# Rebalancing the first FFN's ACT, DVE and PE work: negated top-k maximum on ACT, direct Gelu for the first two activation tiles, earlier bias matmul, and a shifted attention head schedule

A Trainium2 kernel in raw Bass, reviewed for correctness before it was run.

## The reference

~~~python
import numpy as np
import jax
import jax.numpy as jnp
def _softmax(x, axis=-1):
    return jax.nn.softmax(x, axis=axis)
def _gelu(x):
    return jax.nn.gelu(x, approximate=True)
def _silu(x):
    return jax.nn.silu(x)
def _sigmoid(x):
    return jax.nn.sigmoid(x)
def _layernorm(x, axis=-1, eps=1e-05):
    m = jnp.mean(x, axis=axis, keepdims=True)
    v = jnp.var(x, axis=axis, keepdims=True)
    return (x - m) / jnp.sqrt(v + eps)
def _scatter_add(tgt, idx, src, axis=0):
    return tgt.at[idx].add(src)
def _segment_sum(src, seg, n):
    return jax.ops.segment_sum(src, seg, n)
kernel_name = 'mk_hybrid_d1_jaxref_r4_0a2a10'
def setup_inputs(seed: int=0):
    np.random.seed(seed)
    _w = jnp.asarray
    def _L0_attn_a_setup():
        import jax, jax.numpy as jnp
        import numpy as np
        B, T, D_IN, D = (16, 512, 256, 256)
        LN_EPS = 1e-05
        def _lru_forward(x, W_in, b_in, params_log, W_mid, b_mid, w1_w, w1_b, w2_w, w2_b, ln_g, ln_b):
            u = jnp.einsum('btd,edh->ebth', x, W_in) + b_in[:, None, None, :]
            in_r, in_i, o = (u[0], u[1], u[2])
            p = jnp.exp(params_log)
            nu, theta, gamma = (p[0], p[1], p[2])
            lam = jnp.exp(jax.lax.complex(-nu, theta))
            uc = jax.lax.complex(gamma * in_r, gamma * in_i)
            f = jnp.broadcast_to(lam, uc.shape)
            def combine(a, b):
                fa, ua = a
                fb, ub = b
                return (fa * fb, fb * ua + ub)
            _, h = jax.lax.associative_scan(combine, (f, uc), axis=1)
            hidden = jnp.concatenate([h[:, -1, :].real, h[:, -1, :].imag], axis=-1)[None]
            hri = jnp.stack([h.real, h.imag])
            out2 = jnp.einsum('ebtd,edh->ebth', hri, W_mid) + b_mid[:, None, None, :]
            out = out2[0] - out2[1] + o
            y = jax.nn.gelu(out @ w1_w + w1_b, approximate=False)
            y = y @ w2_w + w2_b + out
            mean = jnp.mean(y, axis=-1, keepdims=True)
            var = jnp.var(y, axis=-1, keepdims=True)
            y = (y - mean) * jax.lax.rsqrt(var + LN_EPS) * ln_g + ln_b
            return (y, hidden)
        def _reference_tuple_inner(x, W_in, b_in, params_log, W_mid, b_mid, w1_w, w1_b, w2_w, w2_b, ln_g, ln_b):
            return _lru_forward(x, W_in, b_in, params_log, W_mid, b_mid, w1_w, w1_b, w2_w, w2_b, ln_g, ln_b)
        key = jax.random.key(seed)
        ks = jax.random.split(key, 13)
        s_in = 1.0 / np.sqrt(D_IN)
        s_d = 1.0 / np.sqrt(D)
        x = jax.random.normal(ks[0], (B, T, D_IN), jnp.float32)
        W_in = jax.random.uniform(ks[1], (3, D_IN, D), jnp.float32, -s_in, s_in)
        b_in = jax.random.uniform(ks[2], (3, D), jnp.float32, -s_in, s_in)
        r_min, r_max = (0.9, 0.999)
        u1 = jax.random.uniform(ks[3], (D,), jnp.float32)
        u2 = jax.random.uniform(ks[4], (D,), jnp.float32)
        nu_log = jnp.log(-0.5 * jnp.log(u1 * (r_max ** 2 - r_min ** 2) + r_min ** 2))
        theta_log = jnp.log(u2 * 2.0 * np.pi)
        lam_abs = jnp.exp(-jnp.exp(nu_log))
        gamma_log = jnp.log(jnp.sqrt(1.0 - lam_abs ** 2))
        params_log = jnp.stack([nu_log, theta_log, gamma_log])
        W_mid = jax.random.uniform(ks[5], (2, D, D), jnp.float32, -s_d, s_d)
        b_mid = jax.random.uniform(ks[6], (2, D), jnp.float32, -s_d, s_d)
        w1_w = jax.random.uniform(ks[7], (D, D), jnp.float32, -s_d, s_d)
        w1_b = jax.random.uniform(ks[8], (D,), jnp.float32, -s_d, s_d)
        w2_w = jax.random.uniform(ks[9], (D, D), jnp.float32, -s_d, s_d)
        w2_b = jax.random.uniform(ks[10], (D,), jnp.float32, -s_d, s_d)
        ln_g = jnp.ones((D,), jnp.float32)
        ln_b = jnp.zeros((D,), jnp.float32)
        return {'x': x, 'W_in': W_in, 'b_in': b_in, 'params_log': params_log, 'W_mid': W_mid, 'b_mid': b_mid, 'w1_w': w1_w, 'w1_b': w1_b, 'w2_w': w2_w, 'w2_b': w2_b, 'ln_g': ln_g, 'ln_b': ln_b}
    _L0_attn_a_in = _L0_attn_a_setup()
    def _L0_attn_b_setup():
        import jax, jax.numpy as jnp
        import numpy as np
        B, T = (4, 512)
        D_MODEL = 256
        N_HEADS = 8
        HEAD_DIM = 64
        KV_LRANK = 64
        def _orthogonalize_per_head(w):
            chunks = w.reshape(N_HEADS, HEAD_DIM, D_MODEL)
            def ns(m):
                A = m @ m.T
                Bm = 1.5 * jnp.eye(HEAD_DIM, dtype=m.dtype) - 0.5 * A
                return Bm @ m
            return jax.vmap(ns)(chunks).reshape(w.shape)
        key = jax.random.key(seed)
        ks = jax.random.split(key, 6)
        def lin(k, out_dim, in_dim):
            bound = 1.0 / np.sqrt(in_dim)
            return jax.random.uniform(k, (out_dim, in_dim), jnp.float32, -bound, bound)
        Wq = _orthogonalize_per_head(lin(ks[0], N_HEADS * HEAD_DIM, D_MODEL))
        return {'x': jax.random.normal(ks[1], (B, T, D_MODEL), jnp.float32), 'Wq': Wq, 'Wkv_down': lin(ks[2], KV_LRANK, D_MODEL), 'Wk_up': lin(ks[3], N_HEADS * HEAD_DIM, KV_LRANK), 'Wv_up': lin(ks[4], N_HEADS * HEAD_DIM, KV_LRANK), 'Wo': lin(ks[5], D_MODEL, N_HEADS * HEAD_DIM)}
    _L0_attn_b_in = _L0_attn_b_setup()
    def _L0_ffn_setup():
        import jax, jax.numpy as jnp
        import numpy as np
        B, L, C1, C2, K, K_IN = (4, 256, 256, 256, 32, 32)
        BN_EPS = 1e-05
        def _gated_bottleneck(x2d, conv_w, conv_b, gamma, beta, lin_w, lin_b):
            n = x2d.shape[0]
            g = conv_w.shape[0]
            xc = jnp.einsum('ngf,gf->ng', x2d.reshape(n, g, 4), conv_w) + conv_b
            mean = jnp.mean(xc, axis=0)
            var = jnp.mean((xc - mean) ** 2, axis=0)
            xn = (xc - mean) * jax.lax.rsqrt(var + BN_EPS) * gamma + beta
            xa = jax.nn.gelu(xn, approximate=False)
            return xa @ lin_w.T + lin_b
        key = jax.random.key(seed)
        ks = jax.random.split(key, 8)
        g = C1 // 4
        w_std = (2.0 / C2) ** 0.5
        lin_std = (1.0 / g) ** 0.5
        return {'x': jax.random.normal(ks[0], (B, L, C1), jnp.float32), 'weight': jax.random.normal(ks[1], (C1, C2), jnp.float32) * w_std, 'bias': jnp.zeros((C2,), jnp.float32), 'so_conv_w': jax.random.normal(ks[2], (g, 4), jnp.float32) * 0.5, 'so_conv_b': jnp.zeros((g,), jnp.float32), 'so_gamma': jnp.ones((g,), jnp.float32), 'so_beta': jnp.zeros((g,), jnp.float32), 'so_lin_w': jax.random.normal(ks[3], (C2, g), jnp.float32) * lin_std, 'so_lin_b': jnp.zeros((C2,), jnp.float32), 'si_conv_w': jax.random.normal(ks[4], (g, 4), jnp.float32) * 0.5, 'si_conv_b': jnp.zeros((g,), jnp.float32), 'si_gamma': jnp.ones((g,), jnp.float32), 'si_beta': jnp.zeros((g,), jnp.float32), 'si_lin_w': jax.random.normal(ks[5], (C1, g), jnp.float32) * lin_std, 'si_lin_b': jnp.zeros((C1,), jnp.float32)}
    _L0_ffn_in = _L0_ffn_setup()
    _d = {'L0_attn_a_x': _L0_attn_a_in['x'], 'L0_attn_a_W_in': _L0_attn_a_in['W_in'], 'L0_attn_a_b_in': _L0_attn_a_in['b_in'], 'L0_attn_a_params_log': _L0_attn_a_in['params_log'], 'L0_attn_a_W_mid': _L0_attn_a_in['W_mid'], 'L0_attn_a_b_mid': _L0_attn_a_in['b_mid'], 'L0_attn_a_w1_w': _L0_attn_a_in['w1_w'], 'L0_attn_a_w1_b': _L0_attn_a_in['w1_b'], 'L0_attn_a_w2_w': _L0_attn_a_in['w2_w'], 'L0_attn_a_w2_b': _L0_attn_a_in['w2_b'], 'L0_attn_a_ln_g': _L0_attn_a_in['ln_g'], 'L0_attn_a_ln_b': _L0_attn_a_in['ln_b'], 'L0_attn_b_Wq': _L0_attn_b_in['Wq'], 'L0_attn_b_Wkv_down': _L0_attn_b_in['Wkv_down'], 'L0_attn_b_Wk_up': _L0_attn_b_in['Wk_up'], 'L0_attn_b_Wv_up': _L0_attn_b_in['Wv_up'], 'L0_attn_b_Wo': _L0_attn_b_in['Wo'], 'L0_ffn_weight': _L0_ffn_in['weight'], 'L0_ffn_bias': _L0_ffn_in['bias'], 'L0_ffn_so_conv_w': _L0_ffn_in['so_conv_w'], 'L0_ffn_so_conv_b': _L0_ffn_in['so_conv_b'], 'L0_ffn_so_gamma': _L0_ffn_in['so_gamma'], 'L0_ffn_so_beta': _L0_ffn_in['so_beta'], 'L0_ffn_so_lin_w': _L0_ffn_in['so_lin_w'], 'L0_ffn_so_lin_b': _L0_ffn_in['so_lin_b'], 'L0_ffn_si_conv_w': _L0_ffn_in['si_conv_w'], 'L0_ffn_si_conv_b': _L0_ffn_in['si_conv_b'], 'L0_ffn_si_gamma': _L0_ffn_in['si_gamma'], 'L0_ffn_si_beta': _L0_ffn_in['si_beta'], 'L0_ffn_si_lin_w': _L0_ffn_in['si_lin_w'], 'L0_ffn_si_lin_b': _L0_ffn_in['si_lin_b']}
    _x0 = _d['L0_attn_a_x']
    _d['L0_attn_a_x'] = jax.random.normal(jax.random.fold_in(jax.random.key(seed), 1), (4, 1024, 256), dtype=_x0.dtype)
    del _x0
    return _d
def reference(L0_attn_a_x, L0_attn_a_W_in, L0_attn_a_b_in, L0_attn_a_params_log, L0_attn_a_W_mid, L0_attn_a_b_mid, L0_attn_a_w1_w, L0_attn_a_w1_b, L0_attn_a_w2_w, L0_attn_a_w2_b, L0_attn_a_ln_g, L0_attn_a_ln_b, L0_attn_b_Wq, L0_attn_b_Wkv_down, L0_attn_b_Wk_up, L0_attn_b_Wv_up, L0_attn_b_Wo, L0_ffn_weight, L0_ffn_bias, L0_ffn_so_conv_w, L0_ffn_so_conv_b, L0_ffn_so_gamma, L0_ffn_so_beta, L0_ffn_so_lin_w, L0_ffn_so_lin_b, L0_ffn_si_conv_w, L0_ffn_si_conv_b, L0_ffn_si_gamma, L0_ffn_si_beta, L0_ffn_si_lin_w, L0_ffn_si_lin_b):
    def _L0_attn_a_ref(x, W_in, b_in, params_log, W_mid, b_mid, w1_w, w1_b, w2_w, w2_b, ln_g, ln_b):
        import jax, jax.numpy as jnp
        import numpy as np
        B, T, D_IN, D = (16, 512, 256, 256)
        LN_EPS = 1e-05
        def _lru_forward(x, W_in, b_in, params_log, W_mid, b_mid, w1_w, w1_b, w2_w, w2_b, ln_g, ln_b):
            u = jnp.einsum('btd,edh->ebth', x, W_in) + b_in[:, None, None, :]
            in_r, in_i, o = (u[0], u[1], u[2])
            p = jnp.exp(params_log)
            nu, theta, gamma = (p[0], p[1], p[2])
            lam = jnp.exp(jax.lax.complex(-nu, theta))
            uc = jax.lax.complex(gamma * in_r, gamma * in_i)
            f = jnp.broadcast_to(lam, uc.shape)
            def combine(a, b):
                fa, ua = a
                fb, ub = b
                return (fa * fb, fb * ua + ub)
            _, h = jax.lax.associative_scan(combine, (f, uc), axis=1)
            hidden = jnp.concatenate([h[:, -1, :].real, h[:, -1, :].imag], axis=-1)[None]
            hri = jnp.stack([h.real, h.imag])
            out2 = jnp.einsum('ebtd,edh->ebth', hri, W_mid) + b_mid[:, None, None, :]
            out = out2[0] - out2[1] + o
            y = jax.nn.gelu(out @ w1_w + w1_b, approximate=False)
            y = y @ w2_w + w2_b + out
            mean = jnp.mean(y, axis=-1, keepdims=True)
            var = jnp.var(y, axis=-1, keepdims=True)
            y = (y - mean) * jax.lax.rsqrt(var + LN_EPS) * ln_g + ln_b
            return (y, hidden)
        def _reference_tuple_inner(x, W_in, b_in, params_log, W_mid, b_mid, w1_w, w1_b, w2_w, w2_b, ln_g, ln_b):
            return _lru_forward(x, W_in, b_in, params_log, W_mid, b_mid, w1_w, w1_b, w2_w, w2_b, ln_g, ln_b)
        return _reference_tuple_inner(x, W_in, b_in, params_log, W_mid, b_mid, w1_w, w1_b, w2_w, w2_b, ln_g, ln_b)[0]
    def _L0_attn_b_ref(x, Wq, Wkv_down, Wk_up, Wv_up, Wo):
        import jax, jax.numpy as jnp
        import numpy as np
        B, T = (4, 512)
        D_MODEL = 256
        N_HEADS = 8
        HEAD_DIM = 64
        KV_LRANK = 64
        def _orthogonalize_per_head(w):
            chunks = w.reshape(N_HEADS, HEAD_DIM, D_MODEL)
            def ns(m):
                A = m @ m.T
                Bm = 1.5 * jnp.eye(HEAD_DIM, dtype=m.dtype) - 0.5 * A
                return Bm @ m
            return jax.vmap(ns)(chunks).reshape(w.shape)
        b, t, _ = x.shape
        q = (x @ Wq.T).reshape(b, t, N_HEADS, HEAD_DIM)
        kv_latent = x @ Wkv_down.T
        k = (kv_latent @ Wk_up.T).reshape(b, t, N_HEADS, HEAD_DIM)
        v = (kv_latent @ Wv_up.T).reshape(b, t, N_HEADS, HEAD_DIM)
        scale = HEAD_DIM ** (-0.5)
        scores = jnp.einsum('bqhd,bkhd->bhqk', q, k) * scale
        attn = jax.nn.softmax(scores, axis=-1)
        out = jnp.einsum('bhqk,bkhd->bqhd', attn, v)
        out = out.reshape(b, t, N_HEADS * HEAD_DIM)
        return out @ Wo.T
    def _L0_ffn_ref(x, weight, bias, so_conv_w, so_conv_b, so_gamma, so_beta, so_lin_w, so_lin_b, si_conv_w, si_conv_b, si_gamma, si_beta, si_lin_w, si_lin_b):
        import jax, jax.numpy as jnp
        import numpy as np
        B, L, C1, C2, K, K_IN = (4, 256, 256, 256, 32, 32)
        BN_EPS = 1e-05
        def _gated_bottleneck(x2d, conv_w, conv_b, gamma, beta, lin_w, lin_b):
            n = x2d.shape[0]
            g = conv_w.shape[0]
            xc = jnp.einsum('ngf,gf->ng', x2d.reshape(n, g, 4), conv_w) + conv_b
            mean = jnp.mean(xc, axis=0)
            var = jnp.mean((xc - mean) ** 2, axis=0)
            xn = (xc - mean) * jax.lax.rsqrt(var + BN_EPS) * gamma + beta
            xa = jax.nn.gelu(xn, approximate=False)
            return xa @ lin_w.T + lin_b
        b, l, c1 = x.shape
        c2 = weight.shape[1]
        x2d = x.reshape(b * l, c1)
        bi = jnp.arange(b)[:, None, None]
        li = jnp.arange(l)[None, :, None]
        score_out = jax.nn.softmax(_gated_bottleneck(x2d, so_conv_w, so_conv_b, so_gamma, so_beta, so_lin_w, so_lin_b).reshape(b, l, c2), axis=-1)
        s_v_out, s_i_out = jax.lax.top_k(score_out, K)
        full = jnp.einsum('blc,co->blo', x, weight)
        out_k = jnp.take_along_axis(full, s_i_out, axis=-1) * s_v_out
        out_branch = jnp.zeros((b, l, c2), x.dtype).at[bi, li, s_i_out].add(out_k)
        score_in = jax.nn.softmax(_gated_bottleneck(x2d, si_conv_w, si_conv_b, si_gamma, si_beta, si_lin_w, si_lin_b).reshape(b, l, c1), axis=-1)
        s_v_in, s_i_in = jax.lax.top_k(score_in, K_IN)
        x_gated = jnp.take_along_axis(x, s_i_in, axis=-1) * s_v_in
        x_sparse = jnp.zeros((b, l, c1), x.dtype).at[bi, li, s_i_in].add(x_gated)
        in_branch = jnp.einsum('blc,co->blo', x_sparse, weight)
        return out_branch + in_branch + bias
    x = L0_attn_a_x
    x = x + _L0_attn_a_ref(_layernorm(x, axis=-1), L0_attn_a_W_in, L0_attn_a_b_in, L0_attn_a_params_log, L0_attn_a_W_mid, L0_attn_a_b_mid, L0_attn_a_w1_w, L0_attn_a_w1_b, L0_attn_a_w2_w, L0_attn_a_w2_b, L0_attn_a_ln_g, L0_attn_a_ln_b)
    x = x + _L0_ffn_ref(_layernorm(x, axis=-1), L0_ffn_weight, L0_ffn_bias, L0_ffn_so_conv_w, L0_ffn_so_conv_b, L0_ffn_so_gamma, L0_ffn_so_beta, L0_ffn_so_lin_w, L0_ffn_so_lin_b, L0_ffn_si_conv_w, L0_ffn_si_conv_b, L0_ffn_si_gamma, L0_ffn_si_beta, L0_ffn_si_lin_w, L0_ffn_si_lin_b)
    x = x + _L0_attn_b_ref(_layernorm(x, axis=-1), L0_attn_b_Wq, L0_attn_b_Wkv_down, L0_attn_b_Wk_up, L0_attn_b_Wv_up, L0_attn_b_Wo)
    x = x + _L0_ffn_ref(_layernorm(x, axis=-1), L0_ffn_weight, L0_ffn_bias, L0_ffn_so_conv_w, L0_ffn_so_conv_b, L0_ffn_so_gamma, L0_ffn_so_beta, L0_ffn_so_lin_w, L0_ffn_so_lin_b, L0_ffn_si_conv_w, L0_ffn_si_conv_b, L0_ffn_si_gamma, L0_ffn_si_beta, L0_ffn_si_lin_w, L0_ffn_si_lin_b)
    return x
_drawn_inputs = setup_inputs
def setup_inputs(seed=0):
    import zlib
    import numpy as np
    out = dict(_drawn_inputs(seed))
    spreads = {'L0_attn_a_ln_g': (1.0, 0.2),
     'L0_attn_a_ln_b': (0.0, 0.1),
     'L0_ffn_bias': (0.0, 0.1),
     'L0_ffn_so_conv_b': (0.0, 0.8),
     'L0_ffn_so_gamma': (1.0, 0.6),
     'L0_ffn_so_beta': (0.0, 0.8),
     'L0_ffn_so_lin_b': (0.0, 0.8),
     'L0_ffn_si_conv_b': (0.0, 0.8),
     'L0_ffn_si_gamma': (1.0, 0.6),
     'L0_ffn_si_beta': (0.0, 0.8),
     'L0_ffn_si_lin_b': (0.0, 0.8)}
    factors = {'L0_attn_a_w1_b': 5.363,
     'L0_attn_b_Wq': 8.0,
     'L0_attn_b_Wkv_down': 2.775,
     'L0_attn_b_Wk_up': 8.0,
     'L0_attn_b_Wv_up': 2.68,
     'L0_ffn_weight': 5.251,
     'L0_ffn_so_conv_w': 8.0,
     'L0_ffn_so_lin_w': 8.0,
     'L0_ffn_si_conv_w': 8.0,
     'L0_ffn_si_lin_w': 8.0}
    for name, (base, spread) in spreads.items():
        noise = np.random.default_rng([zlib.crc32(name.encode()), seed]).standard_normal(out[name].shape)
        drawn = base * np.exp(spread * noise) if base else spread * noise
        out[name] = jnp.asarray(drawn.astype(out[name].dtype))
    for name, factor in factors.items():
        out[name] = (out[name] * factor).astype(out[name].dtype)
    return out
~~~

## The kernel before

This version passed the check below.

Parts that the change does not touch are left out, as marked.

~~~python
import math
from contextlib import ExitStack
import concourse.bass as bass
from concourse import mybir
F32 = mybir.dt.float32
F16 = mybir.dt.float16
BF16 = mybir.dt.bfloat16
ALU = mybir.AluOpType
ACT = mybir.ActivationFunctionType
X = mybir.AxisListType.X
P = 128
ROWS = 4096
D = 256
KB2 = D // P
CH = 512
NCH = ROWS // CH
TPC = CH // P
NT = ROWS // P
BATCH = 4
TIME = ROWS // BATCH
NH = 8
HD = 64
TOPK = 32
ROUNDS = TOPK // 8
EPS = 1e-5
PI = 3.141592653589793
ROUND_MAGIC = 1.5 * 2.0 ** 23
TWO_PI_HI = 6.28125
TWO_PI_LO = 2.0 * PI - TWO_PI_HI
TAKEN = -3.0e38
M_UNIT = 64.0
SM_SCALE = HD ** -0.5
P_SHIFT = 8 * math.log(2.0) / SM_SCALE
RING = TIME // P
GROUP = 4
GROUPS = NH // 2
Q_RING = 4
B_IN, P_LOG, B_MID, W1B, W2B = 0, 6, 12, 16, 18
def hybrid_block_kernel(nc, x_in, W_in, b_in, params_log, W_mid, b_mid, w1_w, w1_b, w2_w, w2_b,
# ... lines 40 to 43 left out
    with ctx:
        def sb(name, shape, dt=F32):
            return ctx.enter_context(nc.sbuf_tensor(name, shape, dt))
        def sem(name):
            return ctx.enter_context(nc.semaphore(name))
# ... lines 49 to 86 left out
        ARENA = 27800
# ... lines 88 to 193 left out
        psum = ctx.enter_context(nc.psum_tensor("banks", [P, 8, 512], F32))
# ... lines 195 to 237 left out
        f_bn = sem("f_bn_step")
        f_xa_all = sem("f_gelu")
        f_z = sem("f_z")
        f_zs = sem("f_z_gating")
        f_xa = sem("f_xa")
        f_tps = sem("f_zT_psum")
        f_zT = sem("f_zT")
        f_lps = sem("f_logits_psum")
        f_lg = sem("f_logits")
        f_k = [sem("f_topk_out"), sem("f_topk_in")]
        f_nm = sem("f_neg_max")
        f_e = sem("f_exp")
        f_er = sem("f_exp_rest")
# ... lines 251 to 279 left out
        a_hi = sem("a_exp_high")
        a_lD = sem("a_exp_low_dve")
        a_lP = sem("a_exp_low_pool")
        a_ops = sem("a_out_psum")
        a_O = sem("a_out")
        a_ft = sem("a_oT_psum")
        a_fe = sem("a_oT")
        a_fm = sem("a_final_psum")
        a_fx = sem("a_final")
        s_out = sem("s_out")
        CREDIT = {"l_y": 1, "f_x": 2, "f_fs": 2, "f_gs": 2, "f_er": 1}
        with_credit = {"l_y": l_y, "f_x": f_x, "f_fs": f_fs, "f_gs": f_gs, "f_er": f_er}
        CLEARED = 6
        LN_FFN1, LN_ATTN, LN_FFN2 = NCH, 2 * NCH, 3 * NCH
        ITEMS = NH * 2
        KT = TIME // P
        MX = TPC
        ALL = BATCH * ITEMS
        FINALS = TIME // P
        QUERY_AT = {(0, 0): (1, 0), (1, 0): (1, 1), (4, 0): (2, 0), (5, 0): (2, 1), (8, 0): (3, 0), (9, 0): (3, 1),
                    (12, 1): (4, 0), (13, 0): (4, 1)}
        OUT_TURN_AT = {(1, 1): 0, (2, 1): 1, (3, 1): 2, (5, 1): 3, (6, 1): 4, (7, 1): 5, (14, 1): 6, (15, 1): 7}
        OUT_FINAL_AT = {(2, 0): 0, (3, 0): 1, (4, 1): 2, (6, 0): 3, (7, 0): 4, (8, 1): 5, (15, 0): 6, (0, 1): 7}
        TURN_AT = {(9, 1): (0, 0), (10, 0): (0, 1), (10, 1): (1, 0), (11, 0): (1, 1)}
        KEYS_AT = {(11, 1): 0, (12, 0): 1}
        LATENT_AT = {(13, 1): 0, (14, 0): 1}
        ROWS_AT = {1 + r: r for r in range(2 * TPC)}
        HEAD_ROWS_AT = {7 + r: r for r in range(2 * TPC)}
        HEAD_TURN_AT = {11: (0, 0), 12: (0, 1), 15: (1, 0), 16: (1, 1)}
        HEAD_KEYS_AT = {17: 0, 19: 1}
        HEAD_LATENT_AT = {21: 0, 23: 1}
        HEAD_QUERY_AT = {25: 0, 27: 1}
        HEAD_STATS_AT = {5: 0, 9: 1}
        STATS_AT = {0: 0, 3: 1}
        group_of = {("ffn", 0): NCH, ("ffn", 1): NCH + 1}
        for B in range(BATCH + 1):
            for what in ((("ffn", 2 * B + 2),) if B + 1 < BATCH else ()) + (
                    (("out", 2 * B - 3),) if B > 1 else ()) + (
                    (("ffn", 2 * B + 3),) if B + 1 < BATCH else ()) + (
                    (("out", 2 * B - 2),) if B else ()) + (
                    (("out", 2 * B - 1),) if B == BATCH else ()):
                group_of[what] = NCH + len(group_of)
        LOW_DVE, LOW_POOL = (0, 4), (1, 2, 3, 5, 6, 7)
        def low_done(W, kt):
            if kt in LOW_DVE:
                return W * len(LOW_DVE) + LOW_DVE.index(kt) + 1
            return W * len(LOW_POOL) + LOW_POOL.index(kt) + 1
        def over_chunks(engine, step):
            for n in range(NCH):
                step(n, n % 2, behind=n > 0, ahead1=n + 1 < NCH, ahead2=n + 2 < NCH, ahead4=n + 4 < NCH)
        def place(W):
            B, w = W // ITEMS, W % ITEMS
            hh, c = w // 2, w % 2
            return B, hh, c, hh % Q_RING
        def query_done(W):
            B, hh, c, slot = place(W)
            return ((B * GROUPS + hh // 2) * 2 + c) * 2 + hh % 2 + 1
        def beside(W, slot):
            B, w = W // ITEMS, W % ITEMS
            at, onward = (w, slot), B + 1 < BATCH
            late = 2 if at == (0, 1) else 1
            return (("query", B * GROUPS + QUERY_AT[at][0], QUERY_AT[at][1])
                    if at in QUERY_AT and (w < 12 or onward) else
                    ("out_turn", (B - 1) * FINALS + OUT_TURN_AT[at], None) if at in OUT_TURN_AT and B else
                    ("out_final", (B - late) * FINALS + OUT_FINAL_AT[at], None) if at in OUT_FINAL_AT and B >= late else
                    ("turn", B + 1, TURN_AT[at]) if at in TURN_AT and onward else
                    ("keys", B + 1, KEYS_AT[at]) if at in KEYS_AT and onward else
                    ("latent", B + 1, LATENT_AT[at]) if at in LATENT_AT and onward else
                    (None, None, None))
        def wait_from(engine, sem_, value):
            if value > 0:
# ... lines 351 to 389 left out
        def _(sp):
            for dst, src in small:
                sp.dma_start(dst, src, allow_slow_non_contiguous=True).then_inc(s_w1, 16)
            sp.dma_start(x[:, 0:TPC, :], x_rows[:, 0:TPC, :]).then_inc(s_x, 16)
            for dst, src in matrices:
# ... lines 395 to 397 left out
            for dst, src in large:
                sp.dma_start(dst, src, allow_slow_non_contiguous=True).then_inc(s_w, 16)
            with sp.Fori(2, NCH) as n:
                sp.wait_ge(s_x, n * 16)
# ... lines 402 to 418 left out
        def _(pool):
# ... lines 420 to 422 left out
            nc.gpsimd.memset(minus_half[:, :], -0.5).then_inc(s_const, 1)
            nc.gpsimd.memset(bias_ones[:, :], 1.0).then_inc(s_const, 1)
            nc.gpsimd.memset(bias_rows[:, :], 0.0).then_inc(s_const, 1)
            nc.gpsimd.memset(lin[:, :], 0.0).then_inc(s_const, 1)
            pool.wait_ge(s_const, 1)
# ... lines 428 to 525 left out
            def bn(f):
# ... lines 527 to 530 left out
                pool.wait_ge(f_bn, 5 * f + 2)
                nc.gpsimd.tensor_tensor(bn_scale[:, :], bn_tmp[:, :], bnp[:, 1:2], ALU.mult).then_inc(f_bn, 1)
                pool.wait_ge(f_bn, 5 * f + 3)
                nc.gpsimd.tensor_tensor(bn_var[:, :], bmv[:, 0:1], bn_scale[:, :], ALU.mult).then_inc(f_bn, 1)
                pool.wait_ge(f_bn, 5 * f + 4)
                nc.gpsimd.tensor_tensor(bn_bias[:, :], bnp[:, 2:3], bn_var[:, :], ALU.subtract).then_inc(f_bn, 1)
            def tail(f, t, p):
                T = t + f * NT
# ... lines 539 to 614 left out
        def _(act):
            act.wait_ge(s_w1, N_W1)
            nc.scalar.activation(expd, prm[:, P_LOG:P_LOG + 6], ACT.Exp).then_inc(s_act0, 1)
            act.wait_ge(s_act0, 1)
            nc.scalar.activation(decay, expd[:, 0:2], ACT.Exp, scale=-1.0).then_inc(s_act0, 1)
            act.wait_ge(s_ang, 1)
            nc.scalar.activation(trig, ang_n, ACT.Sin).then_inc(s_act0, 1)
# ... lines 622 to 628 left out
            def zT_chunk(n, c, banks):
                for k in range(KB2):
                    act.wait_ge(s_tps, n * 2 + k + 1)
                    nc.scalar.activation(zT[c][:, k, :], ps[banks + k][:, :], ACT.Copy).then_inc(s_zT, 1)
            def lru_z(n, c):
                act.wait_ge(ln_p, n * 4 + 4)
# ... lines 635 to 638 left out
            def lru_u(n, c, qs):
                for q in qs:
                    e, m = q // 2, q % 2
                    act.wait_ge(l_ups, n * 4 + q + 1)
                    nc.scalar.activation(u[c][e][:, m, :], ps[2 + q % 2][:, :], ACT.Identity,
                                         bias=gbias[:, q:q + 1], scale=expd[:, 4 + m:5 + m]).then_inc(l_u, 1)
            def lru_yhat(n):
                act.wait_ge(l_r2, n * 4 + 4)
                if not (isinstance(n, int) and n == 0):
                    act.wait_ge(l_x, n + 0)
                for j in range(TPC):
                    nc.scalar.activation(yhat[:, j, :], ps[6 + j // 2][:, D * (j % 2):D * (j % 2) + D],
                                         ACT.Identity, bias=ynmr[:, j:j + 1],
                                         scale=yrs[:, j:j + 1]).then_inc(l_y, 1)
            act.wait_ge(s_par, 1)
            lru_z(0, 0)
# ... lines 655 to 657 left out
            def put(n, dsts, cols):
# ... lines 659 to 662 left out
                for dst in dsts:
                    last = nc.scalar.activation(dst, src, ACT.Copy)
                last.then_inc(s_ev0, 1)
            for k in range(KB2):
                act.wait_ge(s_pe0, k + 1)
                nc.scalar.activation(lin[0:HD, k * P:k * P + P], ps[4 + k][0:HD, 0:P], ACT.Copy)
                nc.scalar.activation(lin[HD:P, D + k * P:D + k * P + P], ps[4 + k][HD:P, 0:P],
                                     ACT.Copy).then_inc(s_ev0, 1)
            for k in range(KB2):
                put(2 + k, [WdT[:, k, 0:HD], WdT[:, k, HD:P]], HD)
# ... lines 673 to 679 left out
            def lru_step(n, c, behind, ahead1, ahead2, ahead4):
# ... lines 681 to 684 left out
                for m in range(KB2):
                    act.wait_ge(l_ops, n * 2 + m + 1)
                    nc.scalar.activation(outT[:, m, :], ps[4 + m][:, :], ACT.Identity,
                                         bias=obias[:, m:m + 1]).then_inc(l_o, 1)
                    nc.scalar.activation(outT2[:, m, :], ps[4 + m][:, :], ACT.Identity,
                                         bias=obias2[:, m:m + 1]).then_inc(l_o, 1)
                if ahead2:
                    lru_u(n + 2, c, (0, 1))
                for m in range(KB2):
                    act.wait_ge(l_y1ps, n * 2 + m + 1)
                    nc.scalar.activation(y1T[:, m, :], ps[6 + m][:, :], ACT.Gelu,
                                         bias=prm[:, W1B + m:W1B + m + 1]).then_inc(l_y1, 1)
                if ahead2:
                    lru_u(n + 2, c, (2, 3))
# ... lines 699 to 705 left out
            lru_yhat(NCH - 1)
            def z_tile(t, dst):
                return nc.scalar.activation(dst.unsqueeze(1), x[:, bass.ds(t, 1), :], ACT.Identity,
                                            bias=rs[:, bass.ds(t, 1), 1], scale=rs[:, bass.ds(t, 1), 0])
            def ffn_z(f, t, p):
                z_tile(t, zf[p]).then_inc(f_z, 1)
            def ffn_zs(f, t, p):
                T = t + f * NT
                if not (isinstance(T, int) and T < 2):
                    act.wait_ge(f_s, T - 1)
                    act.sem_inc(s_turn, 1)
                z_tile(t, zs[p]).then_inc(f_zs, 1)
            def ffn_zT(f, t, p):
                T = t + f * NT
                act.wait_ge(f_tps, T + 1)
                nc.scalar.activation(zfT[p], ps[0][:, 0:D].rearrange("p (k c) -> p k c", k=KB2),
                                     ACT.Copy).then_inc(f_zT, 1)
            def ffn_logits(f, t, p):
                T = t + f * NT
                act.wait_ge(f_lps, T + 1)
                nc.scalar.activation(lg[p], ps[1][:, :].rearrange("p (k c) -> p k c", k=2),
                                     ACT.Copy).then_inc(f_lg, 1)
            def ffn_exp(f, t, p):
                T = t + f * NT
                if not (isinstance(T, int) and T < 2):
                    act.wait_ge(f_d, T * 2 - 2)
                    act.wait_ge(f_ri, T - 1)
                act.wait_ge(f_nm, T + 1)
                for i in range(2):
                    nc.scalar.activation(ex[p][:, i, :], lg[p][:, i, :], ACT.Exp, bias=nm[p][:, i:i + 1],
                                         accum_out=sm[p][:, i:i + 1]).then_inc(f_e, 1)
            def ffn_rest(f, t, p):
                T = t + f * NT
                for i in (1, 0):
                    act.wait_ge(f_k[i], T * 8 + 8)
                    nc.scalar.activation(exr[p][:, i, :], wk[p][:, i, 1, :], ACT.Exp,
                                         bias=nm[p][:, i:i + 1]).then_inc(f_er, 1)
            def ffn_xa(f, t, p):
                T = t + f * NT
                if not (isinstance(T, int) and T < 2):
                    act.wait_ge(f_lps, T - 1)
                    act.sem_inc(s_turn, 1)
                nc.scalar.activation(xa[p], xcT[:, bass.ds(t * P, P)], ACT.Copy).then_inc(f_xa, 1)
            def ffn_gs(f, t, p):
                T = t + f * NT
                act.wait_ge(f_gps, T + 1)
                nc.scalar.activation(gs[p], ps[(3, 6)[p]][:, 0:D], ACT.Copy, scale=rinv[p][:, 1:2]).then_inc(f_gs, 1)
            def ffn_fs(f, t, p):
                T = t + f * NT
                act.wait_ge(f_ri, T + 1)
                act.wait_ge(f_fps, T + 1)
                nc.scalar.activation(fs[p], ps[(2, 5)[p]][:, 0:D], ACT.Copy, scale=rinv[p][:, 0:1]).then_inc(f_fs, 1)
            def ffn_sT(f, t, p):
                T = t + f * NT
                act.wait_ge(f_sps, T + 1)
                nc.scalar.activation(sxT[p], ps[4][:, 0:D].rearrange("p (k c) -> p k c", k=KB2),
                                     ACT.Copy).then_inc(f_sT, 1)
            def ffn(f):
                base = LN_FFN2 if f else LN_FFN1
                ready = [4 * (group_of["out", n] if f else n) + 4 for n in range(NCH)]
                if f:
                    act.wait_ge(n_p, ready[1])
                    for c in range(2):
                        z_rows_of(c, z_rows[c])
                zT_chunk(base, 0, 0)
                for n in range(NCH - 2):
                    c = n % 2
                    act.wait_ge(n_p, ready[n + 2])
                    z_rows_of(n + 2, z_rows[c])
                    zT_chunk(n + (base + 1), 1 - c, 2 * (1 - c))
                zT_chunk(base + NCH - 1, 1, 2)
                for p in range(2):
                    ffn_z(f, p, p)
                    ffn_zs(f, p, p)
                    ffn_zT(f, p, p)
                act.wait_ge(f_bn, 5 * (f + 1))
                act.wait_ge(f_xc, NCH * (f + 1))
                for n in range(NCH):
                    nc.scalar.activation(xcT[:, n * CH:n * CH + CH], xcT[:, n * CH:n * CH + CH], ACT.Gelu,
                                         bias=bn_bias[:, 0:1], scale=bn_scale[:, 0:1]).then_inc(f_xa_all, 1)
                    if n == 0:
                        act.wait_ge(f_xa_all, NCH * f + 1)
                        ffn_xa(f, 0, 0)
                        ffn_xa(f, 1, 1)
                    if n in (1, 3):
                        ffn_logits(f, n // 2, n // 2)
                act.wait_ge(f_xa_all, NCH * (f + 1))
                ffn_exp(f, 0, 0)
                for t in range(NT - 2):
                    q = t % 2
                    ffn_z(f, t + 2, q)
                    ffn_xa(f, t + 2, q)
                    ffn_rest(f, t, q)
                    ffn_zT(f, t + 2, q)
                    ffn_exp(f, t + 1, 1 - q)
                    ffn_logits(f, t + 2, q)
                    ffn_sT(f, t, q)
                    ffn_fs(f, t, q)
                    ffn_zs(f, t + 2, q)
                    ffn_gs(f, t, q)
                    if f == 0:
                        head(t)
                ffn_rest(f, NT - 2, 0)
                ffn_exp(f, NT - 1, 1)
                ffn_sT(f, NT - 2, 0)
                ffn_fs(f, NT - 2, 0)
                ffn_gs(f, NT - 2, 0)
                ffn_rest(f, NT - 1, 1)
                ffn_sT(f, NT - 1, 1)
                ffn_fs(f, NT - 1, 1)
                ffn_gs(f, NT - 1, 1)
            def attn_row(B, r):
                c, j = r // TPC, r % TPC
                t = (B * 2 + c) * TPC + j
                if j == 0:
                    act.wait_ge(n_p, 4 * group_of["ffn", B * 2 + c] + 4)
                last = nc.scalar.activation(z_rows[c][:, j, :], x[:, t, :], ACT.Identity,
                                            bias=rs[:, t, 1:2], scale=rs[:, t, 0:1])
                if j == TPC - 1:
                    last.then_inc(s_z, 1)
            def turned(B, c, k, bank):
                n = LN_ATTN + B * 2 + c
                act.wait_ge(s_tps, n * 2 + k + 1)
                nc.scalar.activation(zT[c][:, k, :], ps[bank][:, :], ACT.Copy).then_inc(s_zT, 1)
            def keys(B, c, bank):
                cs = slice(c * CH, c * CH + CH)
                act.wait_ge(a_kps, B * 2 + c + 1)
                nc.scalar.activation(kA[B % 2][:, cs], ps[bank][:, :], ACT.Copy).then_inc(a_k, 1)
                nc.scalar.activation(kB[B % 2][0:HD, cs], ps[bank][0:HD, :], ACT.Copy).then_inc(a_k, 1)
            def latent(B, c, bank):
                act.wait_ge(a_lps, B * 2 + c + 1)
                nc.scalar.activation(latR[B % 2][:, c * TPC:c * TPC + TPC, 0:HD],
                                     ps[bank][:, 0:TPC * HD].rearrange("p (t d) -> p t d", t=TPC),
                                     ACT.Copy).then_inc(a_l, 1)
            def query(G, c, odd, bank):
                half = slice(HD * odd, HD * odd + HD)
                act.wait_ge(a_qps, G * 2 + c + 1)
                nc.scalar.activation(qA[half, (2 * G + odd) % Q_RING, c * CH:c * CH + CH], ps[bank][half, :],
                                     ACT.Copy).then_inc(a_q, 1)
            def out_turned(J, bank):
                act.wait_ge(a_ft, J + 1)
                nc.scalar.activation(oT[J % 2], ps[bank][:, :].rearrange("p (a b) -> p a b", a=NH // 2),
                                     ACT.Copy).then_inc(a_fe, 1)
            def max_scaled(W):
                act.wait_ge(a_mx, W * MX + MX)
                wait_from(act, a_qm, 16 * (W - 1))
                nc.scalar.activation(mx_row[W % 2], mx[W % 2], ACT.Copy, scale=-1.0 / M_UNIT,
                                     bias=P_SHIFT / M_UNIT).then_inc(a_cv, 1)
            def exps(W, kt):
                if W:
                    act.wait_ge(a_lD if kt in LOW_DVE else a_lP, low_done(W - 1, kt))
                act.wait_ge(a_sps, W * KT + kt + 1)
                nc.scalar.activation(pr[:, kt, :], ps[6 + kt % 2][:, :], ACT.Exp, scale=SM_SCALE).then_inc(a_P, 1)
            def high(W, kt):
                c = W % 2
                if kt == 0:
                    wait_from(act, a_ops, W - 1)
                act.wait_ge(a_P, W * KT + kt + 1)
                nc.scalar.activation(pr_hi[c][:, kt, :], pr[:, kt, :], ACT.Copy).then_inc(a_hi, 1)
            def head(t):
                if t in HEAD_ROWS_AT:
                    attn_row(0, HEAD_ROWS_AT[t])
                if t in HEAD_TURN_AT:
                    turned(0, *HEAD_TURN_AT[t], 7)
# ... lines 870 to 907 left out
        def _(dve):
# ... lines 909 to 973 left out
            while m < CH:
# ... lines 975 to 977 left out
                for k in range(KB2):
                    cm, sm_ = cosT[:, k, m - 1:m], sinT[:, k, m - 1:m]
                    c0, s0 = cosT[:, k, 0:m], sinT[:, k, 0:m]
                    nc.vector.tensor_scalar(ta[:, k, 0:m], s0, sm_, None, ALU.mult).then_inc(s_chain, 1)
                    nc.vector.tensor_scalar(tb[:, k, 0:m], c0, sm_, None, ALU.mult).then_inc(s_chain, 1)
                steps[0] += 4
                dve.wait_ge(s_chain, steps[0])
# ... lines 985 to 1047 left out
            dve.wait_ge(s_w2, N_W2)
            nc.vector.tensor_scalar(wmid[:, 1, :, :], wmid[:, 1, :, :], -1.0, None, ALU.mult).then_inc(s_par, 1)
            dve.wait_ge(s_x, 48)
            ln_stats(2, 2)
# ... lines 1052 to 1054 left out
            dve.wait_ge(s_w, N_W)
            link(nc.vector.tensor_copy(bias_rows[0:1, :], brow[0:1, :]))
            for r, below in ((32, 0), (64, 1)):
                link(nc.vector.tensor_copy(bias_rows[r:r + 1, :], brow[r:r + 1, :]))
                link(nc.vector.tensor_tensor(brest[r:r + 1, :], brow[r:r + 1, :], bias_rows[r:r + 1, :], ALU.subtract))
                link(nc.vector.tensor_copy(bias_rows[r:r + 1, :], brest[r:r + 1, :]))
                if below:
                    link(nc.vector.tensor_tensor(brest[r:r + 1, :], brest[r:r + 1, :], bias_rows[r:r + 1, :],
                                                 ALU.subtract))
                    link(nc.vector.tensor_copy(bias_rows[r:r + 1, :], brest[r:r + 1, :]))
            dve.wait_ge(s_prep, 4)
            for k in range(KB2):
# ... lines 1067 to 1077 left out
                if behind:
                    gain(n - 1)
                if n == 0:
                    dve.wait_ge(s_x, 64)
                    ln_stats(3, 3)
                if ahead4:
                    dve.wait_ge(s_x, n * 16 + 80)
                    ln_stats(n + 4, n + 4)
                if behind:
                    dve.wait_ge(l_x, n)
                    next_stats((n - 1) * TPC, (n - 1) * TPC, n - 1, TPC)
            over_chunks(dve, lru_step)
            stats2(NCH - 1)
            gain(NCH - 1)
            def topk_round(f, t, p, r):
                T = t + f * NT
                for i in range(2):
                    src = lg[p][:, i, :] if r == 0 else wk[p][:, i, (r - 1) % 2, :]
                    if r:
                        dve.wait_ge(f_k[i], T * 8 + 2 * r)
                        dve.sem_inc(s_turn, 1)
                    nc.vector.max(m8[p][:, i, r, :], src).then_inc(f_k[i], 1)
                for i in range(2):
                    src = lg[p][:, i, :] if r == 0 else wk[p][:, i, (r - 1) % 2, :]
                    dve.wait_ge(f_k[i], T * 8 + 2 * r + 1)
                    dve.sem_inc(s_turn, 1)
                    nc.vector.match_replace(wk[p][:, i, r % 2, :], m8[p][:, i, r, :], src, TAKEN).then_inc(f_k[i], 1)
                if r == 0:
                    nc.vector.tensor_scalar(nm[p], m8[p][:, :, 0, 0], -1.0, None, ALU.mult).then_inc(f_nm, 1)
            def topk_first(f, t, p):
                T = t + f * NT
                if not (isinstance(T, int) and T < 2):
                    dve.wait_ge(f_er, T * 2 - 2 + CREDIT["f_er"])
                dve.wait_ge(f_lg, T + 1)
                dve.sem_inc(s_turn, 1)
                topk_round(f, t, p, 0)
                topk_round(f, t, p, 1)
            def topk_rest(f, t, p):
                topk_round(f, t, p, 2)
                topk_round(f, t, p, 3)
            def over_sums(f, t, p):
                T = t + f * NT
                if not (isinstance(T, int) and T < 2):
                    dve.wait_ge(f_gs, T - 1 + CREDIT["f_gs"])
                    dve.wait_ge(f_fs, T - 1 + CREDIT["f_fs"])
                dve.wait_ge(f_e, T * 2 + 2)
                nc.vector.reciprocal(rinv[p], sm[p]).then_inc(f_ri, 1)
            def ffn(f):
                with dve.Fori(0, NCH // 2) as i:
                    for c in range(2):
                        n = i * 2 + c
                        dve.wait_ge(f_xc_ps, n + (f * NCH + 1))
                        nc.vector.tensor_scalar(xcT[:, bass.ds(n * CH, CH)], ps[4 + c][:, :], bnp[:, 0:1], None,
                                                ALU.add).then_inc(f_xc, 1)
                        dve.wait_ge(f_xc, n + (f * NCH + 1))
                        dve.sem_inc(s_turn, 1)
                        nc.vector.bn_stats(bst[:, bass.ds(n, 1), :], xcT[:, bass.ds(n * CH, CH)]).then_inc(f_bst, 1)
                dve.wait_ge(f_bst, (NCH + 1) * f + NCH)
                nc.vector.bn_aggr(bmv[:, :], bst[:, :, :]).then_inc(f_bst, 1)
                for t in range(NT):
# ... lines 1138 to 1141 left out
                    if f == 0:
                        head(t)
                over_sums(f, NT - 1, 1)
            def stats_of(kind, chunk, part=(0, 1, 2)):
# ... lines 1146 to 1188 left out
            def low(W, kt):
                c = W % 2
                dve.wait_ge(a_hi, W * KT + kt + 1)
                nc.vector.tensor_tensor(pr_lo[c][:, kt, :], pr[:, kt, :], pr_hi[c][:, kt, :],
                                        ALU.subtract).then_inc(a_lD, 1)
            def head(t):
                if t - 1 in HEAD_KEYS_AT:
                    keys_low(0, HEAD_KEYS_AT[t - 1], 7)
# ... lines 1197 to 1238 left out
        def _(pe):
# ... lines 1240 to 1257 left out
            def lru_step(n, c, behind, ahead1, ahead2, ahead4):
                for m in range(KB2):
                    ms = slice(m * P, m * P + P)
                    for k in range(KB2):
                        mm(ps[4 + m][:, :], win[:, 2, k, ms], zT[c][:, k, :], start=k == 0, stop=False)
                if ahead2:
                    transposes(n + 2, zrow, 0)
                for m in range(KB2):
# ... lines 1266 to 1268 left out
                    for e in range(2):
                        for k in range(KB2):
                            last = mm(ps[4 + m][:, :], wmid[:, e, k, ms], h[c][e][:, k, :],
                                      start=False, stop=e == 1 and k == KB2 - 1)
                    last.then_inc(l_ops, 1)
                if ahead2:
# ... lines 1275 to 1277 left out
                for m in range(KB2):
                    for k in range(KB2):
                        last = mm(ps[6 + m][:, :], w1[:, k, m * P:m * P + P], outT[:, k, :],
                                  start=k == 0, stop=k == KB2 - 1)
                    last.then_inc(l_y1ps, 1)
# ... lines 1283 to 1285 left out
                for j in range(TPC):
                    js = slice(j * P, j * P + P)
                    o = ps[6 + j // 2][:, D * (j % 2):D * (j % 2) + D]
                    for k in range(KB2):
                        mm(o, y1T[:, k, js], w2[:, k, :], start=k == 0, stop=False)
                    for k in range(KB2):
                        last = mm(o[:, k * P:k * P + P], outT2[:, k, js], ident[:, :], start=False,
                                  stop=k == KB2 - 1)
                    if j % 2:
# ... lines 1295 to 1318 left out
            for a in range(NH // 2):
                o = bank_for(8 + a)
                pe.wait_ge(s_ev0, 5 + a)
                for r in (0, HD):
                    last = mm(o[r:r + HD, 0:D], wv_n[r:r + HD, a, :], woT[r:r + HD, a, :], start=True, stop=True)
                last.then_inc(s_pe0, 1)
            for k in range(KB2):
                for odd in range(2):
                    o = bank_for(12 + 2 * k + odd)
                    for a in range(NH // 2):
                        rows = slice(HD * odd, HD * odd + HD)
                        last = mm(o[:, a * HD:a * HD + HD], wq_n[rows, a, k * P:k * P + P], wk_n[rows, a, :],
                                  start=True, stop=True)
                    last.then_inc(s_pe0, 1)
            pe.wait_ge(s_ev0, 16)
            pe.wait_ge(s_par, 2)
            over_chunks(pe, lru_step)
            def ffn_front(f, t, p):
                ffn_z_turned(f, t, p)
                ffn_logits(f, t, p)
            def ffn_z_turned(f, t, p):
                T = t + f * NT
                pe.wait_ge(f_z, T + 1)
                if not (isinstance(T, int) and T == 0):
                    pe.wait_ge(f_zT, T + 0)
                for k in range(KB2):
                    last = nc.tensor.transpose(ps[0][:, k * P:k * P + P], zf[p][:, k * P:k * P + P], ident[:, :])
                last.then_inc(f_tps, 1)
            def ffn_logits(f, t, p):
                T = t + f * NT
                if not (isinstance(T, int) and T == 0):
                    pe.wait_ge(f_lg, T + 0)
                pe.wait_ge(f_xa, T + 1)
                mm(ps[1][:, :], bias_ones[:, :], bias_rows[:, :], start=True, stop=False)
                mm(ps[1][:, :], xa[p], lin[:, :], start=False, stop=True).then_inc(f_lps, 1)
            def ffn_full(f, t, p):
                T = t + f * NT
                pe.wait_ge(f_zT, T + 1)
                pe.wait_ge(f_fs, T - 1 + CREDIT["f_fs"])
                for k in range(KB2):
                    last = mm(ps[(2, 5)[p]][:, 0:D], zfT[p][:, k, :], fW[:, k, :], start=k == 0, stop=k == KB2 - 1)
                last.then_inc(f_fps, 1)
            def ffn_in(f, t, p):
                T = t + f * NT
                pe.wait_ge(f_gs, T - 1 + CREDIT["f_gs"])
                pe.wait_ge(f_s, T + 1)
                for k in range(KB2):
                    last = nc.tensor.transpose(ps[4][:, k * P:k * P + P], sx[p][:, k * P:k * P + P], ident[:, :])
                last.then_inc(f_sps, 1)
                pe.wait_ge(f_sT, T + 1)
                for k in range(KB2):
                    last = mm(ps[(3, 6)[p]][:, 0:D], sxT[p][:, k, :], fW[:, k, :], start=k == 0, stop=k == KB2 - 1)
                last.then_inc(f_gps, 1)
            def ffn(f):
                base = LN_FFN2 if f else LN_FFN1
                transposes(base, z_rows[0], 0)
                transposes(base + 1, z_rows[1], 2)
                def feature_chunk(n, c, ahead):
                    pe.wait_ge(s_zT, (n + base) * 2 + 2)
                    if not (isinstance(n, int) and n < 2):
                        pe.wait_ge(f_xc, n + (f * NCH - 1))
                    for k in range(KB2):
                        last = mm(ps[4 + c][:, :], conv[:, k, :], zT[c][:, k, :], start=k == 0, stop=k == KB2 - 1)
                    last.then_inc(f_xc_ps, 1)
                    if ahead:
# ... lines 1384 to 1390 left out
                for t in range(NT):
# ... lines 1392 to 1394 left out
                    if f == 0:
                        head(t)
                    ffn_in(f, t, t % 2)
            read = [None]
            def turn(B, c, k, bank):
                n = LN_ATTN + B * 2 + c
# ... lines 1401 to 1405 left out
            def keys(B, c, bank, k):
                if k == 0:
                    pe.wait_ge(s_zT, (LN_ATTN + B * 2 + c) * 2 + 2)
                last = mm(ps[bank][:, :], WdT[:, k, :], zT[c][:, k, :], start=k == 0, stop=k == KB2 - 1)
                if k:
                    last.then_inc(a_kps, 1)
            def query(G, c, bank, k):
                if k == 0:
                    pe.wait_ge(s_zT, (LN_ATTN + G // GROUPS * 2 + c) * 2 + 2)
                last = mm(ps[bank][:, :], qkA[:, k, G % GROUPS, :], zT[c][:, k, :], start=k == 0, stop=k == KB2 - 1)
                if k:
                    last.then_inc(a_qps, 1)
            def latent(B, c, bank, half):
                for j in (2 * half, 2 * half + 1):
                    for k in range(KB2):
                        last = mm(ps[bank][:, j * HD:j * HD + HD], zT[c][:, k, j * P:j * P + P],
                                  WdT[:, k, 0:HD], start=k == 0, stop=k == KB2 - 1)
                if half:
# ... lines 1424 to 1431 left out
            def out_final(J, bank, half):
                pe.wait_ge(a_fe, J + 1)
                for a in (2 * half, 2 * half + 1):
                    last = mm(ps[bank][:, 0:D], oT[J % 2][:, a, :], voB[:, a, :], start=a == 0,
                              stop=a == NH // 2 - 1)
                if half:
# ... lines 1438 to 1471 left out
            def scores(W, kt):
# ... lines 1473 to 1480 left out
                mm(o[:, :], kB[B % 2][:, kt * P:kt * P + P], qB[:, slot, c * CH:c * CH + CH],
                   start=False, stop=True).then_inc(a_sps, 1)
            def weighted(W, j):
                B, c = W // ITEMS, W % 2
# ... lines 1485 to 1497 left out
            WEIGHTED_AT = {3: 0, 4: 1, 6: 2, 7: 3}
            def head(t):
                if t in HEAD_TURN_AT:
                    c, k = HEAD_TURN_AT[t]
# ... lines 1502 to 1554 left out
            for j in range(FINALS + 1):
                J = (BATCH - 1) * FINALS + j
# ... lines 1557 to 1564 left out
_INS = ["L0_attn_a_x", "L0_attn_a_W_in", "L0_attn_a_b_in", "L0_attn_a_params_log", "L0_attn_a_W_mid",
# ... lines 1566 to 1571 left out
def kernel(**inputs):
# ... lines 1573 to 1578 left out
    for name in _INS:
        a = _np.ascontiguousarray(inputs[name])
        arrays[f"in_{name}"] = a
        args.append(nc.dram_tensor(f"in_{name}", a.shape, _mybir.dt.from_np(a.dtype), kind="ExternalInput").ap())
    out = nc.dram_tensor("out_0", (BATCH, TIME, D), F32, kind="ExternalOutput").ap()
# ... lines 1584 to 1587 left out
~~~

## The change

The change shortens the FFN's per-tile critical path. The negated row maximum moves from DVE to ACT, where the exponentials use it. The first two `xa` tiles come straight from a Gelu of `xcT` instead of a copy after the in-place pass, and PE issues the bias matmul before it waits for `xa`. ACT's share of the first attention batch now runs before `ffn_sT`, and its row and statistics slots move one tile later to suit.

~~~diff
--- before.py
+++ after.py
@@ -303,14 +303,14 @@
         TURN_AT = {(9, 1): (0, 0), (10, 0): (0, 1), (10, 1): (1, 0), (11, 0): (1, 1)}
         KEYS_AT = {(11, 1): 0, (12, 0): 1}
         LATENT_AT = {(13, 1): 0, (14, 0): 1}
         ROWS_AT = {1 + r: r for r in range(2 * TPC)}
-        HEAD_ROWS_AT = {7 + r: r for r in range(2 * TPC)}
+        HEAD_ROWS_AT = {8 + r: r for r in range(2 * TPC)}
         HEAD_TURN_AT = {11: (0, 0), 12: (0, 1), 15: (1, 0), 16: (1, 1)}
         HEAD_KEYS_AT = {17: 0, 19: 1}
         HEAD_LATENT_AT = {21: 0, 23: 1}
         HEAD_QUERY_AT = {25: 0, 27: 1}
-        HEAD_STATS_AT = {5: 0, 9: 1}
+        HEAD_STATS_AT = {6: 0, 10: 1}
         STATS_AT = {0: 0, 3: 1}
         group_of = {("ffn", 0): NCH, ("ffn", 1): NCH + 1}
         for B in range(BATCH + 1):
             for what in ((("ffn", 2 * B + 2),) if B + 1 < BATCH else ()) + (
@@ -729,8 +729,11 @@
                 T = t + f * NT
                 if not (isinstance(T, int) and T < 2):
                     act.wait_ge(f_d, T * 2 - 2)
                     act.wait_ge(f_ri, T - 1)
+                for i in range(2):
+                    act.wait_ge(f_k[i], T * 8 + 1)
+                nc.scalar.activation(nm[p], m8[p][:, :, 0, 0], ACT.Copy, scale=-1.0).then_inc(f_nm, 1)
                 act.wait_ge(f_nm, T + 1)
                 for i in range(2):
                     nc.scalar.activation(ex[p][:, i, :], lg[p][:, i, :], ACT.Exp, bias=nm[p][:, i:i + 1],
                                          accum_out=sm[p][:, i:i + 1]).then_inc(f_e, 1)
@@ -779,15 +782,14 @@
                     ffn_zs(f, p, p)
                     ffn_zT(f, p, p)
                 act.wait_ge(f_bn, 5 * (f + 1))
                 act.wait_ge(f_xc, NCH * (f + 1))
+                for t in range(2):
+                    nc.scalar.activation(xa[t], xcT[:, t * P:t * P + P], ACT.Gelu,
+                                         bias=bn_bias[:, 0:1], scale=bn_scale[:, 0:1]).then_inc(f_xa, 1)
                 for n in range(NCH):
                     nc.scalar.activation(xcT[:, n * CH:n * CH + CH], xcT[:, n * CH:n * CH + CH], ACT.Gelu,
                                          bias=bn_bias[:, 0:1], scale=bn_scale[:, 0:1]).then_inc(f_xa_all, 1)
-                    if n == 0:
-                        act.wait_ge(f_xa_all, NCH * f + 1)
-                        ffn_xa(f, 0, 0)
-                        ffn_xa(f, 1, 1)
                     if n in (1, 3):
                         ffn_logits(f, n // 2, n // 2)
                 act.wait_ge(f_xa_all, NCH * (f + 1))
                 ffn_exp(f, 0, 0)
@@ -798,14 +800,14 @@
                     ffn_rest(f, t, q)
                     ffn_zT(f, t + 2, q)
                     ffn_exp(f, t + 1, 1 - q)
                     ffn_logits(f, t + 2, q)
+                    if f == 0:
+                        head(t)
                     ffn_sT(f, t, q)
                     ffn_fs(f, t, q)
                     ffn_zs(f, t + 2, q)
                     ffn_gs(f, t, q)
-                    if f == 0:
-                        head(t)
                 ffn_rest(f, NT - 2, 0)
                 ffn_exp(f, NT - 1, 1)
                 ffn_sT(f, NT - 2, 0)
                 ffn_fs(f, NT - 2, 0)
@@ -1101,10 +1103,8 @@
                     src = lg[p][:, i, :] if r == 0 else wk[p][:, i, (r - 1) % 2, :]
                     dve.wait_ge(f_k[i], T * 8 + 2 * r + 1)
                     dve.sem_inc(s_turn, 1)
                     nc.vector.match_replace(wk[p][:, i, r % 2, :], m8[p][:, i, r, :], src, TAKEN).then_inc(f_k[i], 1)
-                if r == 0:
-                    nc.vector.tensor_scalar(nm[p], m8[p][:, :, 0, 0], -1.0, None, ALU.mult).then_inc(f_nm, 1)
             def topk_first(f, t, p):
                 T = t + f * NT
                 if not (isinstance(T, int) and T < 2):
                     dve.wait_ge(f_er, T * 2 - 2 + CREDIT["f_er"])
@@ -1347,10 +1347,10 @@
             def ffn_logits(f, t, p):
                 T = t + f * NT
                 if not (isinstance(T, int) and T == 0):
                     pe.wait_ge(f_lg, T + 0)
+                mm(ps[1][:, :], bias_ones[:, :], bias_rows[:, :], start=True, stop=False)
                 pe.wait_ge(f_xa, T + 1)
-                mm(ps[1][:, :], bias_ones[:, :], bias_rows[:, :], start=True, stop=False)
                 mm(ps[1][:, :], xa[p], lin[:, :], start=False, stop=True).then_inc(f_lps, 1)
             def ffn_full(f, t, p):
                 T = t + f * NT
                 pe.wait_ge(f_zT, T + 1)
~~~

## The check

The check is the build for the chip, then a run in the instruction-level simulator with its race detector on. The run must end, and the outputs must be finite and agree with the reference within bounds. The ways it can end:

A. it passes
B. a data race: two accesses to the same memory (SBUF, PSUM or DRAM) that nothing orders, a PSUM bank conflict among them
C. a semaphore race: a wait that different increments can meet, or an increment or clear that is not ordered with a wait and can change what the wait sees
D. deadlock or hang: instructions wait on each other for ever, whether the build finds the cycle, the simulator stops, or the run times out
E. NaN or inf turns up in an output or on the way
F. wrong values: finite, but they differ from the reference by more than the check allows
G. a read of memory that was never written or still holds another tile's data, or an access out of bounds
H. the build refuses the kernel: no space, an operand or instruction that the hardware rules do not allow, or a check of the builder such as low-precision accumulation
I. the chip stops the program with an error

## The review, before the run

**ACT head against PE head (deadlock).** Row r=3 now falls on t=11, the tile of turn `(0, 0)`, and r=7 falls on t=15, the tile of turn `(1, 0)`.
- PE's `head(t)` precedes `ffn_in(t)`. With ACT's head left after `ffn_gs`, PE would wait for `s_z` while ACT waited for `f_sps`.
- ACT's head now precedes `ffn_sT`, and inside it `attn_row` precedes `turned`, so `s_z` is raised first.
- ACT already needs PE's front for t+2 before `ffn_sT(t)`, so that front must lie in the hidden lines ahead of PE's head. It needs only ACT work that precedes the moved head.
- `ffn_full(t)` needs `f_fs` of t-2. This is closed.

**Statistics.** DVE computes them at t=6 and t=10; ACT waits for `n_p` at t=8 and t=12.
- By then ACT has finished `ffn_gs` of 7 and 11, so Pool can complete those tails.
- `ffn_rest(8)` and `ffn_rest(12)` have already required DVE's later top-k rounds.
- Pool's position is hidden. A lag of zero or one tile is safe. Two tiles would hang only if that tile's own tail came first.

**`nm` on ACT.**
- RAW on `m8`: round 0's `max` raises each `f_k[i]` to T*8+1, exactly the value awaited. All increments come from DVE in order.
- RAW on `nm`: the write raises `f_nm`, and `act.wait_ge(f_nm, T + 1)` follows. There are 32 calls per FFN, so T+1 holds over both.
- WAR on `nm[p]` and `m8[p]`: DVE's `topk_first(T)` waits `f_er` at T*2-2 plus credit 1, so `ffn_rest(T-2)` is done. ACT's new write waits for `f_k` raised after that.
- `lg[p]`: ACT no longer waits for round 0's `match_replace` in `ffn_exp`. Its rewrite still follows `ffn_rest`, which waits `f_k[i]` at T*8+8.
- ACT reads `m8[p][:, :, 0, 0]`, elements 0 and 32 of a partition if the layout is [2, 4, 8]. Meanwhile DVE may write round 1 at elements 8 to 15 and 40 to 47. These are disjoint bytes, unless the detector compares bounding ranges.

**First two `xa` tiles.**
- The reads follow `f_bn` and `f_xc`, so `xcT` and the scales are ready. `f_xa` gets 2 + 30 increments per FFN, as before.
- The old `f_lps` wait is gone. In the second FFN, ACT has already awaited `f_lps` 31 and 32 in `ffn_logits`, so PE has finished with both buffers.
- The next instruction rewrites `xcT[:, 0:512]` in place after the two Gelus read columns 0 to 255, with no semaphore between. This is a same-engine write after read. An in-order engine streams the reads first; the Trainium skill (VectorE: DVE Perf Modes) names read-after-write as the same-engine hazard. No visible line proves that the detector accepts it. **This deserves the least trust.**

**Bias matmul before `f_xa`.**
- `pe.wait_ge(f_lg, T + 0)` still guards `ps[1]` after the first tile of each FFN.
- At T=0 the last reader of bank 1 is ACT's `zT_chunk` for chunk 6. `feature_chunk` has waited for `s_zT` at that chunk.
- `bias_rows` was written before DVE's LRU loop. PE has since waited on DVE through `f_xc`, and on Pool through the normalised tiles.
- No other matmul enters bank 1 before the group stops.

**Other items, safe.**
- Bank 7 is not used by the FFN tile loop. ACT reads it earlier, still behind `s_tps`, `a_kps`, `a_lps` or `a_qps`.
- PE's keys at t=19 may need DVE's low part from t=18. ACT's `ffn_rest(19)` already implies that DVE is past it.
- Rows of `x` and `rs` for the attention norm are touched later than before, so they are no riskier.
- `ACT.Copy` with `scale=-1.0` is exact. Gelu straight into `xa` equals Gelu followed by the copy. Shapes [P, 2] match.

Chances: A 76, B 12, C 2, D 6, E 1, F 1, G 1, H 1, I 0.

Forecast: A

## The result

The version failed with a data race.

~~~text
RaceCondition: Single-core race (core 0)
WRITE(xcT) without proper synchronization with prior op READ(xcT) which is Activation instruction #238, but this WRITE is only synchronized with Activation instructions through #235.
Prior Instruction I-3416 : ACT Activation wait:S[f_xc]>=8 out=[dt.float32@arena_set+2560:[[27800, 128], [1, 128]]] in=[dt.float32@xcT_set:[[4096, 128], [1, 128]], dt.float32@bn_bias_set:[[1, 128], [1, 1]], dt.float32@bn_scale_set:[[1, 128], [1, 1]], 0] func=ActivationFunctionType.Gelu  update:S[f_xa]++1
Current Instruction I-3418 : ACT Activation out=[dt.float32@xcT_set:[[4096, 128], [1, 512]]] in=[dt.float32@xcT_set:[[4096, 128], [1, 512]], dt.float32@bn_bias_set:[[1, 128], [1, 1]], dt.float32@bn_scale_set:[[1, 128], [1, 1]], 0] func=ActivationFunctionType.Gelu  update:S[f_gelu]++1
~~~

## The repair

A later version passed the same check. Against the failing version:

~~~diff
--- before.py
+++ after.py
@@ -780,19 +780,21 @@
                 for p in range(2):
                     ffn_z(f, p, p)
                     ffn_zs(f, p, p)
                     ffn_zT(f, p, p)
                 act.wait_ge(f_bn, 5 * (f + 1))
                 act.wait_ge(f_xc, NCH * (f + 1))
                 for t in range(2):
                     nc.scalar.activation(xa[t], xcT[:, t * P:t * P + P], ACT.Gelu,
                                          bias=bn_bias[:, 0:1], scale=bn_scale[:, 0:1]).then_inc(f_xa, 1)
-                for n in range(NCH):
+                for n in (1, 2, 3, 4, 5, 6, 7, 0):
+                    if n == 0:
+                        act.wait_ge(f_xa, NT * f + 2)
                     nc.scalar.activation(xcT[:, n * CH:n * CH + CH], xcT[:, n * CH:n * CH + CH], ACT.Gelu,
                                          bias=bn_bias[:, 0:1], scale=bn_scale[:, 0:1]).then_inc(f_xa_all, 1)
                     if n in (1, 3):
                         ffn_logits(f, n // 2, n // 2)
                 act.wait_ge(f_xa_all, NCH * (f + 1))
                 ffn_exp(f, 0, 0)
                 for t in range(NT - 2):
                     q = t % 2
                     ffn_z(f, t + 2, q)
~~~

## Why

The fault lies in ACT's `ffn(f)`. The new loop `for t in range(2):` issues `nc.scalar.activation(xa[t], xcT[:, t * P:t * P + P], ACT.Gelu,`, so the two direct Gelus read `xcT` columns 0 to 127 and 128 to 255. The next instruction is the `n = 0` trip of the in-place pass, which writes `xcT[:, 0:512]`. No semaphore wait stands between them, so the write overlaps both reads unguarded.

The message names this pair. I-3416 waits for `S[f_xc]>=8`, which is `NCH * (f + 1)` at f = 0, so it belongs to the first FFN. It reads 128 columns of `xcT` from offset 0 and updates `f_xa`, which makes it the t = 0 Gelu. I-3418 has no wait, reads and writes 512 columns from offset 0 and updates `f_gelu`, the semaphore `f_xa_all`. It is therefore the `n = 0` trip. By code order, the t = 1 Gelu lies between them.

The bound #235 can be explained by counting activations back from #238, if only activations are counted:
- #238 is the t = 0 Gelu.
- #237 is `ffn_zT(f, 1, 1)`.
- #236 is `ffn_zs(f, 1, 1)`.
- #235 is `ffn_z(f, 1, 1)`.

`ffn_zT` waits with `act.wait_ge(f_tps, T + 1)`, and PE raises that value only after `pe.wait_ge(f_z, T + 1)`. So ACT has proof that its own `ffn_z` for tile 1 finished, and of nothing later. This numbering is an inference that fits; the tool does not print it. What is plain is that the detector does not take program order on ACT as order between a read and a later write. It wants the read's completion to be known, through a semaphore wait or an explicit drain.

The earlier version had no such pair. It ran the `n = 0` in-place Gelu first, waited with `act.wait_ge(f_xa_all, NCH * f + 1)`, and only then copied into `xa`. The pass never wrote those columns again. The change turned a guarded read after write into an unguarded write after read.

In the repair, the explicit guard is `act.wait_ge(f_xa, NT * f + 2)` before the `n = 0` trip. `f_xa` rises 2 + 30 = 32 times per FFN and `NT` is 32. The value is 2 in the first FFN and 34 in the second, each reached exactly when both direct Gelus have completed. That puts a real completion order between read and write, so it cures the race and does not merely hide it.

The new order `(1, 2, 3, 4, 5, 6, 7, 0)` leaves the order of the two accesses as it was. It puts seven chunks on other columns in front of the wait, so the wait should cost little; that cost is not shown. Keeping the old order with the wait at `n == 0` should also be correct (not run). The reorder without the wait should also leave a semaphore order, through PE (not run). In the new sequence `ffn_logits(f, 1, 1)` comes before the `n = 0` trip and waits for `f_lps` at T+1, which PE raises after `pe.wait_ge(f_xa, T + 1)`. The explicit wait therefore asks for a value that this chain already implies; in the failing order both `ffn_logits` calls came after the overwrite.

The reorder breaks nothing visible. `f_xa_all` still gets eight increments, and `ffn_logits` is still called for tile 0 and then tile 1. Later `ffn_xa` copies follow `act.wait_ge(f_xa_all, NCH * (f + 1))`.

The negated maximum on ACT, the earlier bias matmul, the moved head and the shifted row and statistics slots stay as they were in the version that passed. They have nothing to do with the failure.

## On a chip

What is shown does not settle harm on a chip. The Trainium skill (TensorE: Matmul & The Clock Gate) calls ScalarE's queue strict FIFO, and its page ScalarE: Activation LUTs says that back-to-back ACTIVATEs overlap by about 93 ns, but neither measures a write after an earlier instruction's read. If the write did overtake the read, `xa` would hold the scale, bias and Gelu applied twice in some columns; only the checker's objection is demonstrated.

## The review in hindsight

The review found the exact pair and called it the place of least trust, yet gave B 12 and forecast A. The step that went wrong is "An in-order engine streams the reads first; the Trainium skill (VectorE: DVE Perf Modes) names read-after-write as the same-engine hazard." It took issue order on ACT as enough order for the detector, and took silence about write after read as permission. The review itself then said "No visible line proves that the detector accepts it", which left the suspicion open.

The code pointed the other way. In the version that passed, the two `xa` copies came after the `n = 0` in-place write and behind `act.wait_ge(f_xa_all, NCH * f + 1)`, so that order of accesses gave no precedent for an unguarded overwrite. Asking which semaphore value told ACT that the two Gelus had completed would have shown that there was none: `f_xa` was raised, but ACT did not wait for it before the overwrite.

The closures of the moved head, `nm`, the `f_xa` counts and the bias matmul are not contradicted: those parts passed unchanged with the repair.

## What to carry to other kernels

When a reader is moved ahead of an in-place update, look for the wait that proves the read complete, even when both instructions sit on one engine. This race detector does not count program order on ACT as order for a write after a read. The reader's own completion semaphore can serve, awaited on the same engine just before the overwrite, with work on other columns placed in between. A suspicion that no line of code closes should carry the forecast.
